# A change to a kernel

A Trainium2 kernel in raw Bass. Each change is traced through the code before it is run; then its result is given, and at the end why.

## The inputs

From the reference program:

~~~python
kernel_name = 'mk_vit_tower_d2_tok_img1024_r4_2649e9'
~~~

The reference program's inputs, by name, type and shape:

~~~text
x: float32 [16, 3, 96, 96]
L0_tok_W: float32 [256, 768]
L0_tok_b: float32 [256]
L0_tok_cls_token: float32 [1, 1, 256]
L0_tok_pos_embed: float32 [1, 37, 256]
L0_attn_w_kv_down: float32 [256, 128]
L0_attn_w_kv_up: float32 [128, 2048]
L0_attn_w_q: float32 [256, 1024]
L0_attn_w_out: float32 [1024, 256]
L0_ffn_gate_w: float32 [8, 256]
L0_ffn_w_gate: float32 [8, 1024, 256]
L0_ffn_w_up: float32 [8, 1024, 256]
L0_ffn_w_down: float32 [8, 256, 1024]
L1_attn_ln1_g: float32 [256]
L1_attn_ln1_b: float32 [256]
L1_attn_Wq: float32 [256, 1024]
L1_attn_Wk: float32 [256, 1024]
L1_attn_Wv: float32 [256, 1024]
L1_attn_Wo: float32 [1024, 256]
L1_attn_ln2_g: float32 [256]
L1_attn_ln2_b: float32 [256]
L1_attn_Wf1: float32 [256, 1024]
L1_attn_Wf2: float32 [1024, 256]
L1_ffn_norm_scale: float32 [256]
L1_ffn_w_router: float32 [8, 256]
L1_ffn_w_up: float32 [8, 1024, 256]
L1_ffn_w_down: float32 [8, 256, 512]
~~~

## The kernel

This version passes the check below. Parts that the changes do not touch are left out, as marked.

~~~python
from contextlib import ExitStack
import concourse.bass as bass
from concourse import mybir
ALU = mybir.AluOpType
ACT = mybir.ActivationFunctionType
AXX = mybir.AxisListType.X
F32 = mybir.dt.float32
F32R = mybir.dt.float32r
BF16 = mybir.dt.bfloat16
U32 = mybir.dt.uint32
P = 128
IMAGES, D, SEQ = 16, 256, 37
TOK = IMAGES * SEQ
KD = D // P
NG, TG = IMAGES // 2, 2 * SEQ
GROUPS = [(TG * g, TG) for g in range(NG)]
TILES = [(t, min(P, TOK - t)) for t in range(0, TOK, P)]
NT = len(TILES)
EARLY = 2 * P
MEETS = [(t0 // TG, (t0 + size - 1) // TG) for t0, size in TILES]
PARTS = [sum(b - a + 1 for a, b in MEETS[:i]) for i in range(NT + 1)]
HALF = TOK // 2
PD = 768
KP = PD // P
HEADS, DH = 16, 64
HD = HEADS * DH
KH = HD // P
RANK = 128
HU = 8
UNITS = NG * HEADS // HU
LAG = 3
NPM = LAG + 1
EXPERTS = 8
GE = NG * EXPERTS
PICKS = SEQ // EXPERTS * 2
# ... lines 36 to 39 left out
DF = 1024
KF = DF // P
BLOCKS = (2 * TOK + EXPERTS * (P - 1)) // P
# ... lines 43 to 46 left out
W0 = 2 * KD * I0 + K0 * D
W1 = KD * 2 * I1 + K1 * D
BANK = 512
# ... lines 50 to 70 left out
def vit_tower(nc, patches_a, patches_b, tok_w, places, add_a, add_b, w_q, w_kvd, w_kvu, w_out, gate_w, w_e0,
              l1_wq, l1_wk, l1_wv, l1_wo, l1_wf1, l1_wf2, params, router, w_e1, consts, out):
    with ExitStack() as ctx:
        base = (nc.sbuf_base + 31) // 32 * 32
        end = nc.sbuf_usable_end
        def put(name, shape, offset, dt=F32):
            size = 4
            for n in shape[1:]:
                size *= n
            return nc.alloc_sbuf_tensor_at(name, shape, dt, offset=offset), offset + (size + 31) // 32 * 32
        def sem(name):
            return ctx.enter_context(nc.semaphore(name))
        at = base
        cst, at = put("cst", [P, NCONST], at)
        ones, at = put("ones", [P, P], at)
        ones_r, at = put("ones_r", [P, P], at, F32R)
        ones_bf, at = put("ones_bf", [P, P], at, BF16)
        before_bf, at = put("before_bf", [P, P], at, BF16)
        chosen, at = put("chosen", [P, NT * EXPERTS], at, BF16)
        neg_half, at = put("neg_half", [P, 1], at)
        par, at = put("par", [P, KD, 5], at)
        gw, at = put("gw", [P, KD, EXPERTS], at)
        rw, at = put("rw", [P, KD, EXPERTS], at)
        stat = []
        for n in range(6):
            s_, at = put(f"stat{n}", [P, 8, 12], at)
            stat.append(s_)
        att_small, at = put("att_small", [P, 2, NPM, 3, HU], at)
        rsm, at = put("rsm", [P, 4, 8 * 8], at)
        idx_u, at = put("idx_u", [P, NT, 8], at, U32)
        picks, at = put("picks", [P, 6, NT * 8], at)
        g_rows, at = put("g_rows", [P, 4, NT * 8], at)
        rows_at = at
        h, r_ = put("h", [P, NT, D], at)
# ... lines 105 to 114 stand in the diff
        bounds, at = put("bounds", [P, 2, EXPERTS], at, mybir.dt.int32)
        B = at
        qt, at = put("qt", [P, KH, TOK], at)
        kt, at = put("kt", [P, KH, TOK], at)
        v, at = put("v", [P, NG, HD], at)
        pm, at = put("pm", [P, NPM, HU * TG], at)
        pt, at = put("pt", [P, 2, HU * TG], at)
        B_end = at
        b = B
        d_idx, b = put("d_idx", [P, P * PICKS], b, F32R)
        xe, _ = put("xe", [P, D], b)
# ... lines 126 to 134 left out
        slot2_at = b
# ... lines 136 to 144 left out
        assert b <= B + 64 * 1024
        b = B + 64 * 1024
# ... lines 147 to 149 left out
        assert b <= B_end
        ft, b = put("ft", [P, KF, TOK], B)
        zeros, _ = put("zeros", [P, BLOCKS + 2, D], B + KH * TOK * 2 * 4)
        phi, b = put("phi", [P, 4, 2, HALF], B + (KH * TOK * 2 + NG * HD) * 4)
        assert b <= B_end
        at = B_end
# ... lines 156 to 163 stand in the diff
        wo1, at = put("wo1", [P, KH, D], at)
        at = max(at, c_)
        wq1_lo, c_ = put("wq1_lo", [P, KD, HD], C, F32R)
# ... lines 167 to 172 stand in the diff
            slot0.append(s_)
        slot0.append(put("slot0_2", [P, W0], slot2_at)[0])
        E1 = E + W0 * 4
        assert at <= end, (at, end)
        pat_a, e_ = put("pat_a", [P, KP, EARLY], E1)
        pat_b, e_ = put("pat_b", [P, KP, TOK - EARLY], e_)
        wtok, e_ = put("wtok", [P, KP, D], e_)
        place_of, e_ = put("place_of", [SEQ, TOK], e_)
        assert e_ <= at
        slot1 = []
        e_ = E
        for n in range(4):
# ... lines 185 to 192 stand in the diff
        wf1, e_ = put("wf1", [P, KD, DF], E1)
        wf2, e_ = put("wf2", [P, KF, D], e_)
        assert e_ <= at
        addp, _ = put("addp", [SEQ, 2, D], B)
        ps = ctx.enter_context(nc.psum_tensor("ps", [P, 8, BANK], F32))
# ... lines 198 to 201 left out
        d_const, d_par = sem("d_const"), sem("d_par")
        d_add, d_tok, d_qkv, d_out0, d_gw = sem("d_add"), sem("d_tok"), sem("d_qkv"), sem("d_out0"), sem("d_gw")
        d_pat = [sem("d_pat_0"), sem("d_pat_1")]
        d_e0 = [sem(f"d_e0_{n}") for n in range(3)]
        d_e1 = [sem(f"d_e1_{n}") for n in range(4)]
        d_l1, d_ffn, d_final = sem("d_l1"), sem("d_ffn"), sem("d_final")
        consts_set = sem("consts_set")
# ... lines 209 to 231 stand in the diff
        gathered, xin_act, xin_dve, pick_cols, spread_set = (
            sem("gathered"), sem("xin_act"), sem("xin_dve"), sem("pick_cols"), sem("spread_set"))
        gu0, silu0, hid0_set, down0, xe_set, comb0 = (
            sem("gu0"), sem("silu0"), sem("hid0_set"), sem("down0"), sem("xe_set"), sem("comb0"))
        h2t_set, h2_set = sem("h2t_set"), sem("h2_set")
        ffn_made, ffn_act = sem("hidden_made"), sem("hidden_act")
        zeros_set, d_zeroed = sem("zeros_set"), sem("d_zeroed")
        logits1, diff1, exped1, chosen_set, ranked, bounds_set = (
            sem("logits1"), sem("diff1"), sem("exped1"), sem("chosen_set"), sem("ranked"), sem("bounds_set"))
        d_sorted, d_xblk, x_turned, xbt_set = sem("d_sorted"), sem("d_xblk"), sem("x_turned"), sem("xbt_set")
# ... lines 242 to 248 stand in the diff
        block = ctx.enter_context(nc.Block())
        @block.sync
        def _(sp):
            def store_blocks(e, e_last):
                first = sp.value_load(bounds[0:1, 0, e:e + 1], min_val=0, max_val=BLOCKS)
                last = sp.value_load(bounds[0:1, 1, e_last:e_last + 1], min_val=1, max_val=BLOCKS)
                with sp.Fori(first, last) as b:
# ... lines 256 to 260 left out
            sp.dma_start(addp[:, 0, :], add_a).then_inc(d_add, 16)
            sp.dma_start(addp[:, 1, :], add_b).then_inc(d_add, 16)
            sp.dma_start(place_of[:], places).then_inc(d_add, 16)
            sp.dma_start(pat_b[:], patches_b).then_inc(d_pat[1], 16)
# ... lines 265 to 280 stand in the diff
                sp.wait_ge(down0, e - 2)
                sp.dma_start(slot0[e % 3][:], w_e0[e]).then_inc(d_e0[e % 3], 16)
            for dst, src in ((wq1, l1_wq), (wk1, l1_wk), (wv1, l1_wv), (wo1, l1_wo)):
                sp.dma_start(dst[:], src).then_inc(d_l1, 16)
            sp.wait_ge(down0, EXPERTS)
            sp.dma_start(wf1[:], l1_wf1).then_inc(d_ffn, 16)
            sp.dma_start(wf2[:], l1_wf2).then_inc(d_ffn, 16)
            sp.wait_ge(a1.v_made, UNITS)
            for n in range(2):
                sp.dma_start(slot1[n][:], w_e1[n]).then_inc(d_e1[n], 16)
            sp.wait_ge(r_ffn.made, NT)
# ... lines 292 to 299 left out
                sp.wait_ge(d_y, 16 * blocks_end + 16)
                sp.sem_inc(stored, 1)
            for i in range(NT - 1):
                sp.wait_ge(out_set, i + 1)
# ... lines 304 to 337 stand in the diff
            return ps[0:dst.shape[0], j % 8, 0:dst.shape[1]]
        @block.tensor
        def _(pe):
            def rows(r, tiles, product, src, step_lag=4, first=0, scores=None, ring=range(4)):
                n = len(tiles)
                for s in range(n + step_lag):
                    if first <= s < n:
                        if s >= len(ring):
                            pe.wait_ge(r.added, s - len(ring) + 1)
                        product(s, ps[0:tiles[s][1], ring[s % len(ring)], 0:D]).then_inc(r.made, 1)
                    if s >= step_lag:
                        i = s - step_lag
                        pe.wait_ge(r.normed, i + 1)
                        if i >= 2:
                            pe.wait_ge(r.xt, i - 1)
                        turn(src[0:tiles[i][1], i, :], tiles[i][1], 4 + i % 2).then_inc(r.turned, 1)
                        if scores is not None and i >= 1:
                            pe.wait_ge(r.xt, i)
                            scores(i - 1)
                if scores is not None:
                    pe.wait_ge(r.xt, n)
                    scores(n - 1)
            def router_scores(xt, weights, spans, made):
                def scores(i):
                    for n, (t0, size) in enumerate(spans):
                        if sum(TILES[i]) - TILES[i][1] < t0 + size <= sum(TILES[i]):
# ... lines 364 to 367 left out
                            last.then_inc(made, 1)
# ... lines 369 to 374 left out
            def projections(a, jobs, deps):
                for j, (operands, _) in enumerate(jobs):
                    if j in deps:
                        for s, n in deps[j]:
                            pe.wait_ge(s, n)
                    if j >= 8:
                        pe.wait_ge((a.by_act, a.by_dve)[j % 2], (j - 8) // 2 + 1)
                    n = len(operands)
                    for k, (lhs, rhs) in enumerate(operands):
                        last = nc.tensor.matmul(job_bank(j, lhs, rhs), lhs, rhs, start=(k == 0), stop=(k == n - 1))
                    last.then_inc(a.made, 1)
            def job_bank(j, lhs, rhs):
                return ps[0:lhs.shape[1], j % 8, 0:rhs.shape[1]]
            def attention(a, values, out_rows, tiles, product):
                for s in range(UNITS + LAG + 1):
                    if s < UNITS:
# ... lines 391 to 400 left out
                        for n in range(HU):
                            m, r = (hs + n) // 2, (hs + n) % 2 * DH
                            cols = slice(gs * TG, (gs + 1) * TG)
# ... lines 404 to 432 left out
                    if i >= 0:
                        pe.wait_ge(a.masked, UNITS - 1 + i // 2 if i < 2 else UNITS)
                        pe.wait_ge(a.y, units_before(sum(tiles[i])))
                        product(i, ps[0:tiles[i][1], i, 0:D]).then_inc(out_rows.made, 1)
            def units_before(token):
                return -(-token // TG) * (HEADS // HU)
            def product_of(lhs, rhs, blocks, tiles):
                def product(s, dst):
                    t0, size = tiles[s]
# ... lines 442 to 447 left out
            def patch_rows(i, dst):
                t0, size = TILES[i]
                if t0 in (0, EARLY):
                    pe.wait_ge(d_pat[t0 // EARLY], 16)
                if i == NT - 1:
                    pe.wait_ge(d_const, 16)
                src, t = (pat_a, t0) if t0 < EARLY else (pat_b, t0 - EARLY)
                for k in range(KP):
                    nc.tensor.matmul(dst, src[:, k, t:t + size], wtok[:, k, :], start=(k == 0), stop=False)
                if i == 0:
                    pe.wait_ge(addp_set, 1)
# ... lines 459 to 466 stand in the diff
            product = product_of(qt, wout, KH, TILES)
            attention(a0, values0, r_out0, TILES, product)
            pe.wait_ge(a0.y, UNITS)
            pe.wait_ge(d_gw, 16)
            rows(r_out0, TILES, product, x, first=LAG + 1, scores=router_scores(xt_a, gw, GROUPS, logits0))
            fresh = [True] * 3
            def residual(tiles):
                for i in tiles:
                    t0, size = TILES[i]
                    for m in range(KD):
                        for bank, col, off, w in column_pieces(t0, size):
# ... lines 478 to 522 left out
            def down_product0(n, done):
# ... lines 524 to 528 left out
                last.then_inc(down0, 1)
            def combine0(e, done):
                pe.wait_ge(xe_set, done)
# ... lines 532 to 538 left out
            pe.wait_ge(d_e0[0], 16)
# ... lines 540 to 542 left out
            with pe.Fori(0, 2) as i:
                for n in (1, 2, 0):
                    e = 3 * i + (n if n else 3)
                    pe.wait_ge(d_e0[n], 16 * i + (16 if n else 32))
# ... lines 547 to 550 left out
            pe.wait_ge(d_e0[1], 16 * 3)
# ... lines 552 to 557 left out
            def h2_rows(s, dst):
                if s == 0:
                    pe.wait_ge(h2t_set, 3)
                t0, size = TILES[s]
                for k in range(KD):
# ... lines 563 to 569 stand in the diff
            pe.wait_ge(a1.by_dve, len(jobs1) // 2)
            product = product_of(qt, wo1, KH, TILES)
            attention(a1, values1, r_out1, TILES, product)
            pe.wait_ge(a1.y, UNITS)
            rows(r_out1, TILES, product, nrm, first=LAG + 1)
            pe.wait_ge(r_out1.xt, NT)
            pe.wait_ge(d_ffn, 32)
            for j in range(2 * KF):
# ... lines 578 to 580 left out
                for k in range(KD):
                    last = nc.tensor.matmul(ps[:, j % 8, 0:HALF], wf1[:, k, m * P:(m + 1) * P],
# ... lines 583 to 625 left out
        def _(act):
            def turned(r, tiles, dst, gain=None, bias=None):
                for i, (t0, size) in enumerate(tiles):
                    act.wait_ge(r.turned, i + 1)
                    src = ps[:, 4 + i % 2, 0:KD * P].rearrange("p (k n) -> p k n", k=KD)[:, :, 0:size]
                    if gain is None:
                        last = nc.scalar.activation(dst[:, :, t0:t0 + size], src, ACT.Copy)
                    for k in range(KD if gain is not None else 0):
                        if bias is None:
                            last = nc.scalar.activation(dst[:, k, t0:t0 + size], src[:, k, :], ACT.Copy,
                                                        scale=par[:, k, gain:gain + 1])
                        else:
                            last = nc.scalar.activation(dst[:, k, t0:t0 + size], src[:, k, :], ACT.Identity,
                                                        scale=par[:, k, gain:gain + 1],
                                                        bias=par[:, k, bias:bias + 1])
                    last.then_inc(r.xt, 1)
            def attention(a, softmax):
                for s in range(UNITS + LAG + 1):
                    if s < UNITS:
                        g, n = s * HU // HEADS, s * HU % HEADS // HU
                        act.wait_ge(a.v_made, s + 1)
                        nc.scalar.activation(v[0:TG, g, n * BANK:(n + 1) * BANK], ps[0:TG, 7, :],
                                             ACT.Copy).then_inc(a.v, 1)
                    u = s - LAG - 1
                    if u >= 0:
                        g, m0 = u * HU // HEADS, u * HU % HEADS // 2
                        act.wait_ge(a.y_made, u + 1)
                        nc.scalar.activation(
                            qt[:, m0:m0 + HU // 2, g * TG:(g + 1) * TG],
                            ps[:, 6, 0:4 * TG].rearrange("p (m n) -> p m n", m=4), ACT.Copy).then_inc(a.y, 1)
                    if softmax and 1 <= s <= UNITS:
                        w = s - 1
                        act.wait_ge(a.shifted, w + 1)
                        nc.scalar.activation(pm[0:TG, w % NPM, :], pm[0:TG, w % NPM, :], ACT.Exp).then_inc(a.expd, 1)
                    u = s - LAG
                    if 0 <= u < UNITS:
                        act.wait_ge(a.pt_made, u + 1)
                        if u >= 2:
                            act.wait_ge(a.y_made, u - 1)
# ... lines 665 to 672 stand in the diff
            act.wait_ge(d_zeroed, 16)
            attention(a0, True)
            turned(r_out0, TILES, xt_a)
            act.wait_ge(shifted0, 1)
# ... lines 677 to 679 left out
            for g in range(0, NG, 2):
                act.wait_ge(gathered, g + 1)
                for k in range(KD):
                    last = nc.scalar.activation(
                        xin_view(g, k), ps[:, 4 + g % 4, k * P:(k + 1) * P].rearrange(
                            "p (b e j) -> p b e j", b=2, e=EXPERTS), ACT.Copy)
                last.then_inc(xin_act, 1)
# ... lines 687 to 710 stand in the diff
                    for k in range(KD):
                        last = nc.scalar.activation(dst[:, k, t0:t0 + size], ps[:, 4 + i % 2, k * P:k * P + size],
# ... lines 713 to 720 stand in the diff
                    act.wait_ge((a1.by_act, a1.by_dve)[j % 2], (j - 4) // 2 + 1)
                nc.scalar.activation(phi[:, j % 4, 0, :], job_result(j, jobs1[j][1]), ACT.Relu,
                                     scale=-1.0).then_inc(a1.relu, 1)
                act.wait_ge(a1.relu, j + 1)
                nc.scalar.activation(phi[:, j % 4, 1, :], phi[:, j % 4, 0, :], ACT.Exp,
                                     scale=-1.0).then_inc(a1.expd, 1)
            attention(a1, False)
            turned(r_out1, TILES, xt_a, GAIN2, BIAS2)
            for j in range(2 * KF):
                c, m = j // KF, j % KF
                act.wait_ge(ffn_made, j + 1)
                nc.scalar.activation(ft[:, m, c * HALF:(c + 1) * HALF], ps[:, j % 8, 0:HALF],
# ... lines 733 to 736 left out
            def load_block(row):
                src = xs[bass.ds(row, P), :] if not isinstance(row, int) else xs[row:row + P, :]
                act.dma_start(xblk[:], src).then_inc(d_xblk, 16)
# ... lines 740 to 751 left out
            with act.Fori(0, blocks_end) as b:
# ... lines 753 to 758 left out
            act.wait_ge(d_xblk, 16 * blocks_end + 32)
            full = (NT - 1) * P
            act.wait_ge(out_set, NT)
            act.dma_start(out[full:TOK, :], orow[0:TOK - full, NT - 1, :]).then_inc(d_final, 16)
# ... lines 763 to 779 stand in the diff
                    last = nc.vector.bn_aggr(s_[0:size, i, 6:8], s_[0:size, i, 0:6])
                link(last)
                col = [s_[:, batch[0]:batch[-1] + 1, n] for n in range(12)]
                if rms:
                    link(nc.vector.tensor_tensor(col[10], col[6], col[6], ALU.mult))
                    return nc.vector.scalar_tensor_tensor(col[8], col[7], EPS_RMS, col[10], ALU.add, ALU.add)
# ... lines 786 to 792 stand in the diff
                for s in range(len(parts) + 1):
                    if s < len(parts):
                        for i in parts[s]:
                            size = tiles[i][1]
                            dve.wait_ge(r.made, i + 1)
                            if addend is None:
                                last = nc.vector.tensor_copy(dst[0:size, i, :], ps[0:size, i % 4, 0:D])
                            else:
                                last = nc.vector.tensor_tensor(dst[0:size, i, :], ps[0:size, i % 4, 0:D],
                                                               addend(i, size), ALU.add)
                            last.then_inc(r.added, 1)
                        dve.wait_ge(r.added, parts[s][-1] + 1)
                        moments(dst, tiles, parts[s], s_).then_inc(r.var, 1)
                    if s >= 1:
                        dve.wait_ge(r.rstd, s)
                        for i in parts[s - 1]:
                            normalise(normed, dst, tiles, i, s_).then_inc(r.normed, 1)
            def attention(a, softmax):
                mask = const("addmask" if softmax else "mulmask", TG)
                for s in range(UNITS + 1):
                    if s < UNITS:
# ... lines 814 to 816 left out
                        dve.wait_ge(a.scored, s + 1)
                        if s >= NPM:
                            dve.wait_ge(a.pt_made, s - NPM + 1)
                        for n in range(2):
                            dst = probs3[:, 4 * n:4 * n + 4, :]
                            src = ps[0:TG, 2 * (s % 2) + n, 0:4 * TG].rearrange("p (h t) -> p h t", h=4)
# ... lines 823 to 827 left out
                        last.then_inc(a.masked, 1)
                        dve.wait_ge(a.masked, s + 1)
                        if softmax:
                            nc.vector.tensor_reduce(att_small[0:TG, 0, b, 0, :], probs3, AXX, ALU.max)\
                                .then_inc(a.maxed, 1)
                        else:
# ... lines 834 to 836 left out
                            nc.vector.reciprocal(att_small[0:TG, 1, b, 2, :], att_small[0:TG, 1, b, 1, :])\
                                .then_inc(a.summed, 1)
                    if softmax and s >= 1:
                        b = (s - 1) % NPM
                        dve.wait_ge(a.expd, s)
                        link(nc.vector.tensor_reduce(att_small[0:TG, 0, b, 1, :],
                                                     pm[0:TG, b, :].rearrange("p (h t) -> p h t", h=HU), AXX, ALU.add))
                        nc.vector.reciprocal(att_small[0:TG, 0, b, 2, :], att_small[0:TG, 0, b, 1, :])\
                            .then_inc(a.summed, 1)
            nc.vector.memset(ones_bf[:], 1.0)
            link(nc.vector.memset(ones[:], 1.0))
            nc.vector.tensor_copy(ones_r[:], ones[:]).then_inc(consts_set, 1)
            nc.vector.memset(zeros[:], 0.0).then_inc(zeros_set, 1)
            dve.wait_ge(stats_set, len(stat))
# ... lines 851 to 857 stand in the diff
            dve.wait_ge(d_const, 16)
            nc.vector.memset(chosen[:], 0.0)
            nc.vector.tensor_copy(before_bf[:], const("before"))
            attention(a0, True)
            rows(r_out0, TILES, h, lambda s, n: h[0:n, s, :], x, stat[1])
            dve.wait_ge(logits0, NG)
            lg = ps[0:TG, 6, 0:GE].rearrange("p (g e) -> p g e", g=NG)
            r3 = [rsm[0:TG, n, :].rearrange("p (g e) -> p g e", g=NG) for n in range(4)]
# ... lines 866 to 868 left out
            nc.vector.tensor_tensor(r3[0], lg, small.unsqueeze(2).broadcast_to([TG, NG, EXPERTS]),
                                    ALU.subtract).then_inc(shifted0, 1)
# ... lines 871 to 887 left out
            tokens = picks[0:GE, 2, 0:2 * PICKS]
# ... lines 889 to 895 left out
            for n in range(2):
                shape = [GE, NG, EXPERTS, PICKS]
# ... lines 898 to 920 left out
                nc.vector.tensor_scalar(spread[:, e, :], const("tokens"), picks[:, 4, e:e + 1], None,
                                        ALU.is_equal).then_inc(spread_set, 1)
            for e in range(EXPERTS + 1):
                for half_ in range(2):
                    if e < EXPERTS:
                        dve.wait_ge(silu0, 2 * e + half_ + 1)
                        if e >= 3:
                            dve.wait_ge(down0, e - 2)
# ... lines 929 to 931 left out
                    if e >= 1 and half_ == 0:
                        dve.wait_ge(down0, e)
# ... lines 934 to 938 left out
                        nc.vector.tensor_tensor(xe_lo[:], xe[:], xe_hi[:].bitcast(F32), ALU.subtract)\
                            .then_inc(xe_set, 1)
            dve.wait_ge(comb0, EXPERTS)
            nc.vector.tensor_copy(xt_a[:, 1, 0:BANK], ps[:, 1, :]).then_inc(h2t_set, 1)
# ... lines 943 to 954 stand in the diff
                    dve.wait_ge(r_mid.rstd2, s - 1)
                    for i in parts[s - 2]:
                        normalise(nrm, z, TILES, i, stat[3]).then_inc(r_mid.normed, 1)
            for i, (t0, size) in enumerate(TILES):
                dve.wait_ge(r_mid.xt, i + 1)
                nc.vector.tensor_tensor(xb_lo[:, :, t0:t0 + size], xt_b[:, :, t0:t0 + size],
                                        xb_hi[:, :, t0:t0 + size].bitcast(F32), ALU.subtract).then_inc(x_split, 1)
            for j, (_, dst) in enumerate(jobs1):
                done = (a1.by_act, a1.by_dve)[j % 2]
                dve.wait_ge(a1.expd, j + 1)
                nc.vector.scalar_tensor_tensor(dst, job_result(j, dst), 1.0, phi[:, j % 4, 1, :],
                                               ALU.add, ALU.max).then_inc(done, 1)
            attention(a1, False)
# ... lines 968 to 971 left out
            for s in range(len(parts) + 2):
                if s < len(parts):
                    for i in parts[s]:
                        size = TILES[i][1]
                        dve.wait_ge(r_ffn.made, i + 1)
                        nc.vector.tensor_tensor(h2[0:size, i, :], ps[0:size, i % 4, 0:D], h2[0:size, i, :],
                                                ALU.add).then_inc(r_ffn.added, 1)
                    dve.wait_ge(r_ffn.added, parts[s][-1] + 1)
                    moments(h2, TILES, parts[s], stat[5]).then_inc(r_ffn.var, 1)
                if 1 <= s <= len(parts):
                    dve.wait_ge(r_ffn.rstd, s)
# ... lines 983 to 985 left out
                    moments(w_rows, TILES, parts[s - 1], stat[0], rms=True).then_inc(r_ffn.var2, 1)
                if s >= 2:
                    dve.wait_ge(r_ffn.rstd2, s - 1)
# ... lines 989 to 1008 left out
            shape = [P, NT, EXPERTS]
# ... lines 1010 to 1081 left out
        def _(pool):
            for s_ in stat:
                nc.gpsimd.memset(s_[:], 1.0).then_inc(stats_set, 1)
# ... lines 1085 to 1089 left out
            def root(n, tiles, var, rstd, s_):
                b = batches(tiles)[n]
                pool.wait_ge(var, n + 1)
                nc.gpsimd.tensor_tensor(s_[:, b[0]:b[-1] + 1, 9], s_[:, b[0]:b[-1] + 1, 8],
                                        neg_half[:].broadcast_to([P, len(b)]), ALU.pow).then_inc(rstd, 1)
            def attention(a, softmax):
                shape = [TG, HU, TG]
                for s in range(UNITS + 2):
                    if s >= 2:
                        b = (s - 2) % NPM
                        p3 = pm[0:TG, b, :].rearrange("p (h t) -> p h t", h=HU)
                        pool.wait_ge(a.summed, s - 1)
                        nc.gpsimd.tensor_tensor(p3, p3, att_small[0:TG, 0 if softmax else 1, b, 2, :].unsqueeze(2)
                                                .broadcast_to(shape), ALU.mult).then_inc(a.p, 1)
                    if softmax and s < UNITS:
                        p3 = pm[0:TG, s % NPM, :].rearrange("p (h t) -> p h t", h=HU)
# ... lines 1106 to 1123 stand in the diff
                    if s < n:
# ... lines 1125 to 1135 stand in the diff
            pool.wait_ge(d_zeroed, 16)
            pool.wait_ge(pos_set, 1)
            for i, (_, size) in enumerate(TILES):
                for n in range(2):
# ... lines 1140 to 1143 left out
            for n, done in enumerate((d_low, None)):
                pool.wait_ge(stored, n + 1)
                for i, (_, size) in enumerate(TILES):
                    nc.gpsimd.indirect_dma_start(
                        out=picked[0:size, n, i, :], out_offset=None, in_=xs,
                        in_offset=bass.IndirectOffsetOnAxis(ap=pos[0:size, n, i:i + 1], axis=0))\
                        .then_inc(done or d_high[i], 16)
# ... lines 1151 to 1154 left out
    def put(name, value):
        a, b = CONST[name]
        c[0:value.shape[0], a:b] = value
# ... lines 1158 to 1171 left out
def kernel(**inputs):
# ... lines 1173 to 1178 left out
    def blocks(w):
# ... lines 1180 to 1190 left out
    E = EXPERTS
# ... lines 1192 to 1213 left out
    args = [nc.dram_tensor(k, v.shape, _mybir.dt.from_np(v.dtype), kind="ExternalInput").ap()
            for k, v in arrays.items()]
    args.append(nc.dram_tensor("out_rows", (TOK, D), F32, kind="ExternalOutput").ap())
# ... lines 1217 to 1219 left out
~~~

## The check

Each version is built for the chip and then run in the instruction-level simulator with its race detector on. The run must end, and the outputs must be finite and agree with the reference within bounds. A version can fail by a data race, a semaphore race, a deadlock, NaN or inf, wrong values, a read of memory that it has not written, or a refusal by the build. The simulator fills memory that was never written with NaN and refuses most reads of bytes that still belong to an earlier tile.

## Change 1, to the kernel above

~~~diff
--- before.py
+++ after.py
@@ -105,10 +105,14 @@
         x, r_ = put("x", [P, NT, D], r_)
         h2, r_ = put("h2", [P, NT, D], rows_at)
         z, r_ = put("z", [P, NT, D], r_)
+        xa_hi, _ = put("xa_hi", [P, KD, TOK], r_, F32R)
         nrm, at = put("nrm", [P, NT, D], r_)
         xt_a, at = put("xt_a", [P, KD, TOK], at)
         xt_b, at = put("xt_b", [P, KD, TOK], at)
         xb_hi, _ = put("xb_hi", [P, KD, TOK], at - 2 * ((KD * TOK * 4 + 31) // 32 * 32), F32R)
+        xa_lo, _ = put("xa_lo", [P, KD, TOK], at - 2 * ((KD * TOK * 4 + 31) // 32 * 32), F32R)
+        lat_hi, lat_at = put("lat_hi", [P, 1, TOK], at - (KD * TOK * 4 + 31) // 32 * 32, F32R)
+        lat_lo, _ = put("lat_lo", [P, 1, TOK], lat_at, F32R)
         xb_lo, _ = put("xb_lo", [P, KD, TOK], at - (KD * TOK * 4 + 31) // 32 * 32, F32R)
         rank, at = put("rank", [P, 6, NT * EXPERTS], at)
         pos, at = put("pos", [P, 2, NT], at, U32)
@@ -156,8 +160,11 @@
         C = at
         wq0, c_ = put("wq0", [P, KD, HD], C)
         wkvd, c_ = put("wkvd", [P, KD, RANK], c_)
-        wkvu, c_ = put("wkvu", [P, 2 * HD], c_)
+        wkvu, c_ = put("wkvu", [P, 1, 2 * HD], c_)
         wout, c_ = put("wout", [P, KH, D], c_)
+        wq0_lo, _ = put("wq0_lo", [P, KD, HD], C, F32R)
+        wkvd_lo, l_ = put("wkvd_lo", [P, KD, RANK], _, F32R)
+        wkvu_lo, l_ = put("wkvu_lo", [P, 1, 2 * HD], l_, F32R)
         wq1, at = put("wq1", [P, KD, HD], C)
         wk1, at = put("wk1", [P, KD, HD], at)
         wv1, at = put("wv1", [P, KD, HD], at)
@@ -167,6 +174,11 @@
         wk1_lo, c_ = put("wk1_lo", [P, KD, HD], c_, F32R)
         wv1_lo, c_ = put("wv1_lo", [P, KD, HD], c_, F32R)
         E = at
+        wq0_hi, e_ = put("wq0_hi", [P, KD, HD], E, F32R)
+        wkvd_hi, e_ = put("wkvd_hi", [P, KD, RANK], e_, F32R)
+        wkvu_hi, e_ = put("wkvu_hi", [P, 1, 2 * HD], e_, F32R)
+        assert e_ <= E + W0 * 4
+        parts0 = ((wkvd, wkvd_hi, wkvd_lo), (wq0, wq0_hi, wq0_lo), (wkvu, wkvu_hi, wkvu_lo))
         slot0 = []
         for n in range(2):
             s_, at = put(f"slot0_{n}", [P, W0], at)
@@ -185,8 +197,9 @@
             s_, e_ = put(f"slot1_{n}", [P, W1], e_)
             slot1.append(s_)
         assert e_ <= at and E + 2 * W1 * 4 == E1
-        wq1_hi, e_ = put("wq1_hi", [P, KD, HD], E, F32R)
-        wk1_hi, e_ = put("wk1_hi", [P, KD, HD], e_, F32R)
+        wq1_hi, b = put("wq1_hi", [P, KD, HD], slot2_at, F32R)
+        assert b <= B + (KH * TOK * 2 + NG * HD) * 4 and slot2_at >= B + KH * TOK * 2 * 4
+        wk1_hi, e_ = put("wk1_hi", [P, KD, HD], E, F32R)
         wv1_hi, e_ = put("wv1_hi", [P, KD, HD], e_, F32R)
         assert e_ <= E1
         parts1 = ((wq1, wq1_hi, wq1_lo), (wk1, wk1_hi, wk1_lo), (wv1, wv1_hi, wv1_lo))
@@ -209,23 +222,28 @@
         stats_set, addp_set = sem("stats_set"), sem("addp_set")
         dve_step = sem("dve_step")
         class Rows:
-            def __init__(self, name):
+            def __init__(self, name, two=False):
                 self.made, self.added = sem(name + "_made"), sem(name + "_added")
                 self.var, self.rstd = sem(name + "_var"), sem(name + "_rstd")
-                self.var2, self.rstd2 = sem(name + "_var2"), sem(name + "_rstd2")
+                if two:
+                    self.var2, self.rstd2 = sem(name + "_var2"), sem(name + "_rstd2")
                 self.normed, self.turned, self.xt = sem(name + "_normed"), sem(name + "_turned"), sem(name + "_xt")
-        r_tok, r_out0, r_mid, r_out1, r_ffn = [Rows(n) for n in ("tok", "out0", "mid", "out1", "ffn")]
+        r_tok, r_out0, r_mid, r_out1, r_ffn = [Rows(n, n in ("mid", "ffn"))
+                                               for n in ("tok", "out0", "mid", "out1", "ffn")]
         class Att:
-            def __init__(self, name):
+            def __init__(self, name, softmax):
                 self.made = sem(name + "_proj")
                 self.by_act, self.by_dve = sem(name + "_by_act"), sem(name + "_by_dve")
-                self.relu = sem(name + "_relu")
-                self.scored, self.masked, self.maxed = sem(name + "_scored"), sem(name + "_masked"), sem(name + "_maxed")
-                self.shifted, self.expd, self.summed = sem(name + "_shifted"), sem(name + "_expd"), sem(name + "_summed")
+                self.scored, self.masked = sem(name + "_scored"), sem(name + "_masked")
+                self.expd, self.summed = sem(name + "_expd"), sem(name + "_summed")
+                if softmax:
+                    self.maxed, self.shifted = sem(name + "_maxed"), sem(name + "_shifted")
+                else:
+                    self.relu = sem(name + "_relu")
                 self.p, self.pt_made, self.pt = sem(name + "_p"), sem(name + "_pt_made"), sem(name + "_pt")
                 self.y_made, self.y = sem(name + "_y_made"), sem(name + "_y")
                 self.v_made, self.v = sem(name + "_v_made"), sem(name + "_v")
-        a0, a1 = Att("a0"), Att("a1")
+        a0, a1 = Att("a0", True), Att("a1", False)
         logits0, shifted0, exped0 = sem("logits0"), sem("shifted0"), sem("exped0")
         affinity_set, affinity_made, d_ready, picks_made, onehot_set = (
             sem("affinity_set"), sem("affinity_made"), sem("d_ready"), sem("picks_made"), sem("onehot_set"))
@@ -242,7 +260,9 @@
         gu1, silu1, hid1_set, down1, y_set, d_y, pos_set, out_set = (
             sem("gu1"), sem("silu1"), sem("hid1_set"), sem("down1"), sem("y_set"), sem("d_y"), sem("pos_set"),
             sem("out_set"))
-        w_high, w_split, x_high, x_split = sem("w_high"), sem("w_split"), sem("x_high"), sem("x_split")
+        w0_high, w0_split, w0_split_up, x0_high, lat_high = (
+            sem("w0_high"), sem("w0_split"), sem("w0_split_up"), sem("x0_high"), sem("lat_high"))
+        w_high, w_split, x_split = sem("w_high"), sem("w_split"), sem("x_split")
         stored = sem("stored")
         d_low, d_high = sem("d_low"), [sem(f"d_high_{i}") for i in range(NT)]
         xs = nc.dram_tensor("xs", ((BLOCKS + 2) * P, D), F32, kind="Internal").ap()
@@ -265,16 +285,17 @@
             sp.dma_start(cst[:], consts).then_inc(d_const, 16)
             sp.dma_start(wkvd[:], w_kvd).then_inc(d_qkv, 16)
             sp.dma_start(wq0[:], w_q).then_inc(d_qkv, 16)
-            sp.dma_start(wkvu[:], w_kvu).then_inc(d_qkv, 16)
+            sp.dma_start(wkvu[:, 0, :], w_kvu).then_inc(d_qkv, 16)
             sp.dma_start(wout[:], w_out).then_inc(d_out0, 16)
             sp.dma_start(gw[:], gate_w).then_inc(d_gw, 16)
             sp.dma_start(rw[:], router).then_inc(d_par, 16)
             sp.dma_start(par[:], params).then_inc(d_par, 16)
-            sp.dma_start(slot0[0][:], w_e0[0]).then_inc(d_e0[0], 16)
             sp.wait_ge(zeros_set, 1)
             sp.dma_start(xs.rearrange("(n p) d -> p n d", p=P), zeros[:]).then_inc(d_zeroed, 16)
             sp.wait_ge(r_tok.made, NT)
             sp.dma_start(slot0[1][:], w_e0[1]).then_inc(d_e0[1], 16)
+            sp.wait_ge(a0.v_made, UNITS)
+            sp.dma_start(slot0[0][:], w_e0[0]).then_inc(d_e0[0], 16)
             sp.wait_ge(r_out0.made, NT)
             sp.dma_start(slot0[2][:], w_e0[2]).then_inc(d_e0[2], 16)
             for e in range(3, EXPERTS):
@@ -304,34 +325,39 @@
                 sp.dma_start(out[i * P:(i + 1) * P, :], orow[:, i, :]).then_inc(d_final, 16)
             sp.wait_ge(d_final, 16 * NT)
         MID_BANKS = [0, 1, 2, 3, 6]
-        def half(src, c):
-            return [src[:, k, c * HALF:(c + 1) * HALF] for k in range(KD)]
+        def half(c):
+            return slice(c * HALF, (c + 1) * HALF)
+        def chunks(w):
+            width = w.shape[2]
+            return [(k, slice(c, min(c + BANK, width))) for k in range(w.shape[1]) for c in range(0, width, BANK)]
+        def in_parts(w, x, blocks, cols, tokens, x_first=False):
+            pairs = [(wp[:, k, cols], xp[:, k, tokens]) for k in range(blocks)
+                     for wp, xp in ((w[0], x[0]), (w[0], x[1]), (w[1], x[0]))]
+            return [(b, a) for a, b in pairs] if x_first else pairs
+        def turned_tile(i, size):
+            return ps[:, 4 + i % 2, 0:KD * P].rearrange("p (k n) -> p k n", k=KD)[:, :, 0:size]
         jobs0 = []
-        lat = xt_b
         for c in range(2):
-            jobs0.append(([(wkvd[:, k, :], half(xt_a, c)[k]) for k in range(KD)],
-                          lat[:, 0, c * HALF:(c + 1) * HALF]))
+            jobs0.append((in_parts(parts0[0][1:], (xa_hi, xa_lo), KD, slice(0, RANK), half(c)), lat_hi[:, 0, half(c)]))
         for c in range(2):
             for m in range(KH):
-                jobs0.append(([(wq0[:, k, m * P:(m + 1) * P], half(xt_a, c)[k]) for k in range(KD)],
-                              qt[:, m, c * HALF:(c + 1) * HALF]))
+                jobs0.append((in_parts(parts0[1][1:], (xa_hi, xa_lo), KD, slice(m * P, (m + 1) * P), half(c)),
+                              qt[:, m, half(c)]))
             for m in range(KH):
-                jobs0.append(([(wkvu[:, m * P:(m + 1) * P], lat[:, 0, c * HALF:(c + 1) * HALF])],
-                              kt[:, m, c * HALF:(c + 1) * HALF]))
-        def in_parts(w, cols, tokens, x_first):
-            pairs = [(wp[:, k, cols], xp[:, k, tokens]) for k in range(KD)
-                     for wp, xp in ((w[0], xb_hi), (w[0], xb_lo), (w[1], xb_hi))]
-            return [(b, a) for a, b in pairs] if x_first else pairs
+                jobs0.append((in_parts(parts0[2][1:], (lat_hi, lat_lo), 1, slice(m * P, (m + 1) * P), half(c)),
+                              kt[:, m, half(c)]))
         jobs1 = []
         for c in range(2):
-            for w, dst in (((wq1_hi, wq1_lo), qt), ((wk1_hi, wk1_lo), kt)):
+            for part, dst in ((parts1[0], qt), (parts1[1], kt)):
                 for m in range(KH):
-                    jobs1.append((in_parts(w, slice(m * P, (m + 1) * P), slice(c * HALF, (c + 1) * HALF), False),
-                                  dst[:, m, c * HALF:(c + 1) * HALF]))
+                    jobs1.append((in_parts(part[1:], (xb_hi, xb_lo), KD, slice(m * P, (m + 1) * P), half(c)),
+                                  dst[:, m, half(c)]))
         def values0(g, n):
-            return [(lat[:, 0, g * TG:(g + 1) * TG], wkvu[:, HD + n * BANK:HD + (n + 1) * BANK])]
+            return in_parts(parts0[2][1:], (lat_hi, lat_lo), 1, slice(HD + n * BANK, HD + (n + 1) * BANK),
+                            slice(g * TG, (g + 1) * TG), x_first=True)
         def values1(g, n):
-            return in_parts((wv1_hi, wv1_lo), slice(n * BANK, (n + 1) * BANK), slice(g * TG, (g + 1) * TG), True)
+            return in_parts(parts1[2][1:], (xb_hi, xb_lo), KD, slice(n * BANK, (n + 1) * BANK),
+                            slice(g * TG, (g + 1) * TG), x_first=True)
         def place(n):
             return n % 2 * 4 + n // 2
         def job_result(j, dst):
@@ -459,8 +485,9 @@
                 return nc.tensor.matmul(dst, place_of[:, t0:t0 + size], addp[:, 0, :], start=False, stop=True)
             rows(r_tok, TILES, patch_rows, x)
             pe.wait_ge(r_tok.xt, NT)
-            pe.wait_ge(d_qkv, 48)
-            projections(a0, jobs0, {2: [(a0.by_act, 1), (a0.by_dve, 1)]})
+            projections(a0, jobs0, {0: [(w0_split, len(chunks(wkvd)) + len(chunks(wq0)))],
+                                    2: [(a0.by_act, 1), (a0.by_dve, 1)],
+                                    2 + KH: [(w0_split_up, len(chunks(wkvu)))]})
             pe.wait_ge(a0.by_act, (len(jobs0) + 1) // 2)
             pe.wait_ge(a0.by_dve, len(jobs0) // 2)
             pe.wait_ge(d_out0, 16)
@@ -563,7 +590,9 @@
                     last = nc.tensor.transpose(dst[:, k * P:(k + 1) * P], xt_a[:, k, t0:t0 + size], ident)
                 return last
             rows(r_mid, TILES, h2_rows, nrm, ring=MID_BANKS)
-            projections(a1, jobs1, {0: [(w_split, 2 * KD), (x_split, 3), (h2_set, NT)], KH: [(w_split, 4 * KD)],
+            projections(a1, jobs1, {0: [(w_split, 2 * KD), (x_split, 3), (h2_set, NT)],
+                                    4: [(r_mid.xt, NT)],
+                                    KH: [(w_split, 4 * KD)],
                                     len(jobs1) // 2: [(x_split, NT)]})
             pe.wait_ge(w_split, 6 * KD)
             pe.wait_ge(a1.by_act, (len(jobs1) + 1) // 2)
@@ -665,8 +694,22 @@
                         nc.scalar.activation(
                             pt[0:TG, u % 2, :].rearrange("p (b n) -> p b n", b=2),
                             ps[0:TG, 4:6, 0:4 * TG], ACT.Copy).then_inc(a.pt, 1)
-            turned(r_tok, TILES, xt_a)
-            for j in range(0, len(jobs0), 2):
+            def high_parts(part, done):
+                w, hi, _ = part
+                for k, cols in chunks(w):
+                    nc.scalar.activation(hi[:, k, cols], w[:, k, cols], ACT.Copy).then_inc(done, 1)
+            act.wait_ge(d_qkv, 48)
+            for part in parts0:
+                high_parts(part, w0_high)
+            for i, (t0, size) in enumerate(TILES):
+                act.wait_ge(r_tok.turned, i + 1)
+                nc.scalar.activation(xa_hi[:, :, t0:t0 + size], turned_tile(i, size), ACT.Copy).then_inc(x0_high, 1)
+            for j in range(2):
+                act.wait_ge(a0.made, j + 1)
+                dst = jobs0[j][1]
+                nc.scalar.activation(dst, job_result(j, dst), ACT.Copy).then_inc(lat_high, 1)
+            act.wait_ge(a0.by_act, 1)
+            for j in range(2, len(jobs0), 2):
                 act.wait_ge(a0.made, j + 1)
                 dst = jobs0[j][1]
                 nc.scalar.activation(dst, job_result(j, dst), ACT.Copy).then_inc(a0.by_act, 1)
@@ -687,24 +730,29 @@
             for half_ in range(2):
                 act.wait_ge(gu0, half_ + 1)
                 nc.scalar.activation(sg0[:, half_, :], ps[:, 4 + 2 * half_, :], ACT.Silu).then_inc(silu0, 1)
-            with act.Fori(1, EXPERTS) as e:
+            def silus(e):
                 for half_ in range(2):
                     act.wait_ge(gu0, 2 * e + half_ + 1)
                     act.wait_ge(hid0_set, 2 * e + half_ - 1)
                     nc.scalar.activation(sg0[:, half_, :], ps[:, 4 + 2 * half_, :], ACT.Silu).then_inc(silu0, 1)
+            with act.Fori(1, EXPERTS - 1) as e:
+                silus(e)
             act.wait_ge(d_l1, 64)
+            act.wait_ge(down0, EXPERTS - 2)
+            high_parts(parts1[0], w_high)
+            silus(EXPERTS - 1)
             act.wait_ge(down0, EXPERTS - 1)
-            for w, hi, _ in parts1:
-                for k in range(KD):
-                    for c in range(2):
-                        nc.scalar.activation(hi[:, k, c * BANK:(c + 1) * BANK], w[:, k, c * BANK:(c + 1) * BANK],
-                                             ACT.Copy).then_inc(w_high, 1)
+            for part in parts1[1:]:
+                high_parts(part, w_high)
             act.wait_ge(comb0, EXPERTS)
             nc.scalar.activation(xt_a[:, 0, 0:BANK], ps[:, 0, :], ACT.Copy).then_inc(h2t_set, 1)
             nc.scalar.activation(xt_a[:, :, BANK:TOK],
                                  ps[:, 2, 0:2 * (TOK - BANK)].rearrange("p (m n) -> p m n", m=2),
                                  ACT.Copy).then_inc(h2t_set, 1)
             act.wait_ge(d_par, 32)
+            for i, (_, size) in enumerate(TILES):
+                act.wait_ge(r_mid.made, i + 1)
+                nc.scalar.activation(h2[0:size, i, :], ps[0:size, MID_BANKS[i], 0:D], ACT.Copy).then_inc(h2_set, 1)
             for i, (t0, size) in enumerate(TILES):
                 act.wait_ge(r_mid.turned, i + 1)
                 for dst in (xb_hi, xt_b):
@@ -713,8 +761,6 @@
                                                     ACT.Identity, scale=par[:, k, GAIN1:GAIN1 + 1],
                                                     bias=par[:, k, BIAS1:BIAS1 + 1])
                 last.then_inc(r_mid.xt, 1)
-            for i, (_, size) in enumerate(TILES):
-                nc.scalar.activation(h2[0:size, i, :], ps[0:size, MID_BANKS[i], 0:D], ACT.Copy).then_inc(h2_set, 1)
             for j in range(len(jobs1)):
                 act.wait_ge(a1.made, j + 1)
                 if j >= 4:
@@ -763,17 +809,14 @@
         @block.vector
         def _(dve):
             steps = [0]
-            h2_made = "h2 as it stands in PSUM"
             def link(ins):
                 steps[0] += 1
                 ins.then_inc(dve_step, 1)
                 dve.wait_ge(dve_step, steps[0])
-            def tile_of(src, i, size):
-                return ps[0:size, MID_BANKS[i], 0:D] if src is h2_made else src[0:size, i, :]
             def moments(src, tiles, batch, s_, rms=False):
                 for i in batch:
                     size = tiles[i][1]
-                    last = nc.vector.bn_stats(s_[0:size, i, 0:6], tile_of(src, i, size))
+                    last = nc.vector.bn_stats(s_[0:size, i, 0:6], src[0:size, i, :])
                 link(last)
                 for i in batch:
                     size = tiles[i][1]
@@ -786,7 +829,7 @@
                 return nc.vector.tensor_scalar(col[8], col[7], EPS_LN, None, ALU.add)
             def normalise(dst, src, tiles, i, s_):
                 size = tiles[i][1]
-                return nc.vector.tensor_scalar(dst[0:size, i, :], tile_of(src, i, size), s_[0:size, i, 6:7],
+                return nc.vector.tensor_scalar(dst[0:size, i, :], src[0:size, i, :], s_[0:size, i, 6:7],
                                                s_[0:size, i, 9:10], ALU.subtract, ALU.mult)
             def rows(r, tiles, dst, addend, normed, s_):
                 parts = batches(tiles)
@@ -851,7 +894,23 @@
             dve.wait_ge(d_add, 48)
             nc.vector.tensor_tensor(addp[:, 0, :], addp[:, 0, :], addp[:, 1, :], ALU.add).then_inc(addp_set, 1)
             rows(r_tok, TILES, h, None, x, stat[0])
-            for j in range(1, len(jobs0), 2):
+            for i, (t0, size) in enumerate(TILES):
+                dve.wait_ge(x0_high, i + 1)
+                nc.vector.tensor_tensor(xa_lo[:, :, t0:t0 + size], turned_tile(i, size),
+                                        xa_hi[:, :, t0:t0 + size].bitcast(F32), ALU.subtract).then_inc(r_tok.xt, 1)
+            n = 0
+            for w, hi, lo in parts0[:2]:
+                for k, cols in chunks(w):
+                    n += 1
+                    dve.wait_ge(w0_high, n)
+                    nc.vector.tensor_tensor(lo[:, k, cols], w[:, k, cols], hi[:, k, cols].bitcast(F32),
+                                            ALU.subtract).then_inc(w0_split, 1)
+            for j in range(2):
+                dve.wait_ge(lat_high, j + 1)
+                nc.vector.tensor_tensor(lat_lo[:, 0, half(j)], job_result(j, jobs0[j][1]),
+                                        lat_hi[:, 0, half(j)].bitcast(F32), ALU.subtract)\
+                    .then_inc((a0.by_act, a0.by_dve)[j], 1)
+            for j in range(3, len(jobs0), 2):
                 dve.wait_ge(a0.made, j + 1)
                 dst = jobs0[j][1]
                 nc.vector.tensor_copy(dst, job_result(j, dst)).then_inc(a0.by_dve, 1)
@@ -943,12 +1002,12 @@
             parts = batches(TILES)
             for s in range(len(parts) + 2):
                 if s < len(parts):
-                    dve.wait_ge(r_mid.made, parts[s][-1] + 1)
-                    moments(h2_made, TILES, parts[s], stat[2]).then_inc(r_mid.var, 1)
+                    dve.wait_ge(h2_set, parts[s][-1] + 1)
+                    moments(h2, TILES, parts[s], stat[2]).then_inc(r_mid.var, 1)
                 if 1 <= s <= len(parts):
                     dve.wait_ge(r_mid.rstd, s)
                     for i in parts[s - 1]:
-                        last = normalise(z, h2_made, TILES, i, stat[2])
+                        last = normalise(z, h2, TILES, i, stat[2])
                     link(last)
                     moments(z, TILES, parts[s - 1], stat[3]).then_inc(r_mid.var2, 1)
                 if s >= 2:
@@ -1106,18 +1165,16 @@
                         pool.wait_ge(a.maxed, s + 1)
                         nc.gpsimd.tensor_tensor(p3, p3, att_small[0:TG, 0, s % NPM, 0, :].unsqueeze(2)
                                                 .broadcast_to(shape), ALU.subtract).then_inc(a.shifted, 1)
+            def low_parts(part, before, made, done):
+                w, hi, lo = part
+                for n, (k, cols) in enumerate(chunks(w)):
+                    pool.wait_ge(made, before + n + 1)
+                    nc.gpsimd.tensor_tensor(lo[:, k, cols], w[:, k, cols], hi[:, k, cols].bitcast(F32),
+                                            ALU.subtract).then_inc(done, 1)
             roots(r_tok.var, r_tok.rstd, TILES, stat[0])
+            low_parts(parts0[2], len(chunks(wkvd)) + len(chunks(wq0)), w0_high, w0_split_up)
             attention(a0, True)
             roots(r_out0.var, r_out0.rstd, TILES, stat[1])
-            def low_parts(w, hi, lo, n):
-                for k in range(KD):
-                    for c in range(2):
-                        n += 1
-                        pool.wait_ge(w_high, n)
-                        cols = slice(c * BANK, (c + 1) * BANK)
-                        nc.gpsimd.tensor_tensor(lo[:, k, cols], w[:, k, cols], hi[:, k, cols].bitcast(F32),
-                                                ALU.subtract).then_inc(w_split, 1)
-                return n
             def two(r, s_a, s_b):
                 n = len(batches(TILES))
                 for s in range(n + 1):
@@ -1125,11 +1182,10 @@
                         root(s, TILES, r.var, r.rstd, s_a)
                     if s >= 1:
                         root(s - 1, TILES, r.var2, r.rstd2, s_b)
-            n = 0
-            for w, hi, lo in parts1[:2]:
-                n = low_parts(w, hi, lo, n)
+            low_parts(parts1[0], 0, w_high, w_split)
+            low_parts(parts1[1], 2 * KD, w_high, w_split)
             two(r_mid, stat[2], stat[3])
-            low_parts(*parts1[2], n)
+            low_parts(parts1[2], 4 * KD, w_high, w_split)
             attention(a1, False)
             roots(r_out1.var, r_out1.rstd, TILES, stat[4])
             two(r_ffn, stat[5], stat[0])
~~~

### Trace

1. Hunks in order.
- Layout: `xa_hi` takes nrm's place, `xa_lo` xt_a's, `lat_hi`/`lat_lo` the two halves of xt_b. `wkvu` gains a dimension. `wq0_lo`, `wkvd_lo`, `wkvu_lo` alias their weights, and the `_hi` copies sit at E, in slot0_0.
- `wq1_hi` moves to slot2_at; wk1_hi and wv1_hi start at E.
- Semaphores: var2/rstd2, maxed/shifted and relu become conditional; w0_high, w0_split, w0_split_up, x0_high, lat_high are new; x_high goes.
- SP: the slot0[0] load moves behind `a0.v_made`.
- Job lists: layer 0 becomes three-term split products.
- PE: new deps for a0; a1 gains `4: [(r_mid.xt, NT)]`.
- ACT: layer-0 high parts, lat copies, `silus` with the last expert peeled, h2 copies before the turns.
- DVE: xa_lo, low weights, lat_lo; moments read h2.
- Pool: `low_parts` generalised.

2. Layout in bytes. TOK=592, KD=2, so one [P, KD, TOK] tile is 4736 B, already a multiple of 32. xt_a is at T and xt_b at T+4736. xa_lo is at T. lat_hi is at T+4736 with 2368 B and lat_lo at T+7104, ending at T+9472. xa_hi needs 4736 B of nrm's 5120. The C group is wq0 8192, wkvd 1024, wkvu 8192; the lo chain starts at C, C+8192, C+9216, exactly in place. `c_` is not overwritten, so `at = max(at, c_)` is unaffected. Hi copies take 17408 B at E; layer 1's former `assert e_ <= E1` held 24576 B in the same slot. Nothing grows.

3. Does the token stage stall, since `r_tok.xt` now comes from DVE after its whole `rows`? PE at s=4 issues product 4 (after added 1), then waits normed 1. All five products are thus issued before any turn, and DVE's rows need only made, Pool's rstd and DVE's own added and dve_step. DVE finishes rows while PE stops at i=2 on `pe.wait_ge(r.xt, 1)`. ACT runs high_parts (d_qkv 48, DMAs issued before the zeros_set wait), then turned 1, then x0_high 1; DVE subtracts and gives xt 1. PE resumes. Closed: no cycle.

4. Banks of that stage: tile i sits in bank 4+i%2. DVE reads it only after `x0_high` i+1, so after ACT. PE rewrites it at i+2 after xt i+1, after both readers. ACT on tile 1 uses bank 5 while DVE uses bank 4. The subtraction has one PSUM input and one SBUF input, which fits the Trainium skill's PSUM page, where a second PSUM input would read as zeros.

5. Counts. chunks(wkvd): 2; chunks(wq0): 4; chunks(wkvu): 4. ACT raises w0_high to 10 in that order. DVE waits 1..6 and raises w0_split to 6; PE job 0 waits 6. Pool waits 7..10 and raises w0_split_up to 4; job 2+KH=10 waits 4. The first kt job is index 10 (2 lat, 8 q). The in-place writes follow ACT's read through w0_high, and PE reads hi behind the split waits.

6. `by_act` now has two incrementers: is that a semaphore race? Job 0's increment is DVE's, after lat_high 1. ACT then executes `act.wait_ge(a0.by_act, 1)` before its first increment, for job 2. So value 1 can only be DVE's. Totals: 1 plus even jobs 2..32 (16) = 17 = (34+1)//2. by_dve, all on DVE, is 1 plus 3..33 (16) = 17. Job 8 waits by_act 1 for bank 0, freed after both ACT and DVE read it. Job 9 waits by_dve 1 likewise. Closed.

7. lat: PE reads lat first at job 10, after by_act 1 and by_dve 1 at job 2; each DVE increment follows ACT's lat_high. Thus hi and lo of both halves are written. The values0 products read the same names, with both operands F32R as values1 has, stationary 74 columns and moving 512.

8. xa_hi and xa_lo reads: PE waits r_tok.xt NT, which covers both. xt_a is rewritten by `turned(r_out0, ...)` after turns that PE issues behind jobs 0..33; the Trainium skill's TensorE page says matmuls complete in program order. nrm is written in r_mid, later still.

9. slot0[0] holds the hi weights until values0 ends. SP waits `a0.v_made` UNITS=16, the count of value units; q and kt products precede on PE, and the DVE and Pool reads precede through the split semaphores. Does SP block anything attention 0 needs? wout, gate and zero DMAs are issued earlier; slot0[1] too. slot0[2] waits r_out0.made, later. Closed.

10. `wq1_hi` overwrites slot0_2, which holds experts 2 and 5. ACT waits `down0 >= 6`, so experts 0..5 are down. 8192 B lies in that slot, whose size W0*4 is at least 17408. The asserts keep it between kt's end and phi; v is its layer-1 alias, written only after a1.v_made, behind the jobs. wk1_hi and wv1_hi use slot0_0 (experts 0, 3, 6) after down0 7. Expert 7 lives in slot0_1, beyond E1.

11. Peeled silu: can ACT's wait for down0 6 before silu 7 deadlock? The loop gives silu 1..6. DVE makes hid(5) and hid(6) without silu 7; at e=6 it waits down0 6 itself after its first half. SP's L1 loads need down0 5 only. PE's loop bodies are partly left out, but it handles e=1..6 in the Fori and 7 after it. A down product of expert 5 needing expert 7's gate would already have conflicted with DVE's own `down0` waits: at e=7 DVE produces hid(7) only after down0 6 at e=6. So no cycle appears.

12. h2 copies first: ACT waits made i+1 and copies banks 0, 1, 2, 3, 6; all five products precede PE's first normed wait. DVE waits h2_set 1..5 before moments, so the reads are of written bytes. h2 aliases h; the residual reads of h precede the h2t copies that h2_rows depends on, by meaning of the accumulation, although the residual body is left out. xb_hi overwrites xt_a after r_mid.turned 1, behind all h2_rows transposes.

13. Did moving h2_set ahead of the turns lose the cover for banks 4 and 5? Formerly h2_set 5 implied the turns were read. Now job 0 waits h2_set 5, which covers banks 0..3 and 6, and job 4, the first in bank 4, waits r_mid.xt 5. Job 5 follows. Tiles 0..2 cover 384 tokens ≥ 296, so x_split 3 suffices for the first half. w_split 4, 8 and 12 match four chunks per weight, and Pool's bases 0, 4, 8 match w_high.

14. Removed members: maxed and shifted are touched under `softmax` only; relu only through a1; var2 only in r_mid and r_ffn. The removed `lat` and two-argument `half` have no remaining printed use.

15. Weighing: no fault was met. The split drops only the lo×lo term, so values stay close. The riskiest access is job 4's write into bank 4 after the reordered h2 copies, closed by `4: [(r_mid.xt, NT)]`; next is wq1_hi over slot0_2, closed by `act.wait_ge(down0, EXPERTS - 2)`. Left-out lines in the expert loop keep a little doubt. The forecast is that the version passes.

Verdict before the run: it passes the check (chance of passing: 86 in 100).

### Result

The version passed the check.

## Why change 1 passed

A near version failed with a data race:

~~~text
PsumBankConflict: PSUM bank conflict (core 0): DVE READ(ps) and the earlier Activation READ(ps) both use PSUM bank 0, partitions 0-31, and nothing orders them: the earlier instruction is Activation instruction #142 and engine DVE is only synchronized with Activation instructions through #141.
Prior Instruction I-3493 : ACT Activation wait:S[mid_made]>=1 out=[dt.float32@h2_72_set:[[1280, 128], [1, 256]]] in=[dt.float32@ps_set:[[4096, 128], [1, 256]], 0, 1, 0] func=ActivationFunctionType.Copy  update:S[h2_set]++1
Current Instruction I-4363 : DVE BNStats wait:S[mid_made]>=2 out=[dt.float32@stat2_61_set:[[96, 128], [1, 6]]] in=[dt.float32@ps_set:[[4096, 128], [1, 256]]] 
~~~

From that version to this one (the hunks that bear on the fault; one other is left out):

~~~diff
--- before.py
+++ after.py
@@ -591,5 +591,7 @@
                 return last
             rows(r_mid, TILES, h2_rows, nrm, ring=MID_BANKS)
-            projections(a1, jobs1, {0: [(w_split, 2 * KD), (x_split, 3), (h2_set, NT)], KH: [(w_split, 4 * KD)],
+            projections(a1, jobs1, {0: [(w_split, 2 * KD), (x_split, 3), (h2_set, NT)],
+                                    4: [(r_mid.xt, NT)],
+                                    KH: [(w_split, 4 * KD)],
                                     len(jobs1) // 2: [(x_split, NT)]})
             pe.wait_ge(w_split, 6 * KD)
@@ -808,15 +810,12 @@
         def _(dve):
             steps = [0]
-            h2_made = "h2 as it stands in PSUM"
             def link(ins):
                 steps[0] += 1
                 ins.then_inc(dve_step, 1)
                 dve.wait_ge(dve_step, steps[0])
-            def tile_of(src, i, size):
-                return ps[0:size, MID_BANKS[i], 0:D] if src is h2_made else src[0:size, i, :]
             def moments(src, tiles, batch, s_, rms=False):
                 for i in batch:
                     size = tiles[i][1]
-                    last = nc.vector.bn_stats(s_[0:size, i, 0:6], tile_of(src, i, size))
+                    last = nc.vector.bn_stats(s_[0:size, i, 0:6], src[0:size, i, :])
                 link(last)
                 for i in batch:
@@ -831,5 +830,5 @@
             def normalise(dst, src, tiles, i, s_):
                 size = tiles[i][1]
-                return nc.vector.tensor_scalar(dst[0:size, i, :], tile_of(src, i, size), s_[0:size, i, 6:7],
+                return nc.vector.tensor_scalar(dst[0:size, i, :], src[0:size, i, :], s_[0:size, i, 6:7],
                                                s_[0:size, i, 9:10], ALU.subtract, ALU.mult)
             def rows(r, tiles, dst, addend, normed, s_):
@@ -1004,10 +1003,10 @@
             for s in range(len(parts) + 2):
                 if s < len(parts):
-                    dve.wait_ge(r_mid.made, parts[s][-1] + 1)
-                    moments(h2_made, TILES, parts[s], stat[2]).then_inc(r_mid.var, 1)
+                    dve.wait_ge(h2_set, parts[s][-1] + 1)
+                    moments(h2, TILES, parts[s], stat[2]).then_inc(r_mid.var, 1)
                 if 1 <= s <= len(parts):
                     dve.wait_ge(r_mid.rstd, s)
                     for i in parts[s - 1]:
-                        last = normalise(z, h2_made, TILES, i, stat[2])
+                        last = normalise(z, h2, TILES, i, stat[2])
                     link(last)
                     moments(z, TILES, parts[s - 1], stat[3]).then_inc(r_mid.var2, 1)
~~~

The reorder is where it could break. ACT's copies of banks 0, 1, 2, 3 and 6 into h2 now follow `act.wait_ge(r_mid.made, i + 1)` and precede the turns. Before the change they came after every `act.wait_ge(r_mid.turned, i + 1)`, and so behind DVE's PSUM reads through normed and turned.

In the near version DVE still read the same banks: `dve.wait_ge(r_mid.made, parts[s][-1] + 1)` and `moments(h2_made, ...)`. ACT's copies and DVE's first reads then both waited on mid_made alone. The message names the pair: I-3493 (ACT, mid_made >= 1, writing h2) and I-4363 (DVE BNStats, mid_made >= 2), both reading bank 0. The rule comes from the message. The PSUM page agrees: it counts two engines reading one bank and quadrant at once as a collision.

Here `dve.wait_ge(h2_set, parts[s][-1] + 1)` with `moments(h2, ...)` and `normalise(z, h2, ...)` keeps DVE out of those banks and orders its SBUF reads behind ACT.

The reorder also takes cover from banks 4 and 5. PE's last turn waits only r_mid.xt 3 and job 0 x_split 3, so ACT's reads of tile 3 (bank 5) and tile 4 (bank 4) need `4: [(r_mid.xt, NT)]`. The near version lacks that line; a failure from it alone is not run.

The trace in hindsight. The forecast was right. Step 13 closed one real risk of the reorder, banks 4 and 5, with recounted values that hold: job 4, xt 5, 384 against 296 tokens. Step 12 quoted the deciding h2_set wait, but only to show that "the reads are of written bytes"; it never asked whether ACT and DVE share a mid bank, which is what the near run failed on, and step 15 ranked other risks higher. One detail of step 12 is false, without effect on the verdict: DVE does not wait "h2_set 1..5" but `parts[s][-1] + 1`, the end of each batch, and the near message's mid_made >= 2 on the bank 0 read shows that the first of these is 2. Step 11 rested partly on left-out PE loop bodies and step 12 on the left-out residual body; the pass settles both for the simulator, not for the chip.

To carry over. When a PSUM read is moved earlier on one engine, list every other engine that reads or writes that bank and find the wait that now orders each pair, reads against reads included; then check what the moved semaphore used to cover.
